# A change to a kernel

A Trainium2 kernel in Tile for eight cores. Each change is traced through the code before it is run; then its result is given, and at the end why.

## The inputs

From the reference program:

~~~python
kernel_name = 'mk_early_fusion_d1_tok_img768_r4_19c204'
~~~

The reference program's inputs, by name, type and shape, before any split over the cores:

~~~text
x: bfloat16 [16, 3, 96, 96]
txt: bfloat16 [16, 77, 192]
L0_tok_proj_w: bfloat16 [192, 768]
L0_tok_proj_b: bfloat16 [192]
L0_attn_w_qkv: bfloat16 [192, 576]
L0_attn_b_qkv: bfloat16 [576]
L0_attn_scale: bfloat16 [12]
L0_attn_w_proj: bfloat16 [192, 192]
L0_attn_b_proj: bfloat16 [192]
L0_ffn_posembed: bfloat16 [16, 192]
L0_ffn_pos_w: bfloat16 [192, 192]
L0_ffn_pos_b: bfloat16 [192]
L0_ffn_gate_w: bfloat16 [192, 192]
L0_ffn_gate_b: bfloat16 [192]
L0_ffn_eg_w: bfloat16 [16, 96, 192]
L0_ffn_eu_w: bfloat16 [16, 96, 192]
L0_ffn_ed_w: bfloat16 [16, 192, 192]
L0_ffn_sg_w: bfloat16 [192, 384]
L0_ffn_su_w: bfloat16 [192, 384]
L0_ffn_sd_w: bfloat16 [384, 192]
L0_ffn_ln_g: bfloat16 [192]
L0_ffn_ln_b: bfloat16 [192]
L0_ffn_m1_w: bfloat16 [192, 192]
L0_ffn_m1_b: bfloat16 [192]
L0_ffn_m2_w: bfloat16 [192, 192]
L0_ffn_m2_b: bfloat16 [192]
~~~

## The kernel

This version passes the check below. Parts that the changes do not touch are left out, as marked.

~~~python
import concourse.bass as bass
from concourse import mybir
A = mybir.AluOpType
F = mybir.ActivationFunctionType
X = mybir.AxisListType.X
f32 = mybir.dt.float32
bf = mybir.dt.bfloat16
h16 = mybir.dt.float16
i32 = mybir.dt.int32
PSUM = bass.MemoryType.PSUM
# ... lines 11 to 19 stand in the diff
    steps = []
    p = 1
    while p < n:
        k = p
        while k >= 1:
            comps = []
            for j in range(k % p, n - k, 2 * k):
                for i in range(k):
                    a, b = i + j, i + j + k
                    g = a // (2 * p)
                    if g == b // (2 * p) and b < real and g * 2 * p + p < real:
                        comps.append((a, b))
            steps.append((k, comps))
            k //= 2
        p *= 2
    need = set(range(keep))
    out = []
    for k, c in reversed(steps):
        cc = [(a, b, a in need, b in need) for a, b in c if a in need or b in need]
        for a, b, _, _ in cc:
            need |= {a, b}
# ... lines 41 to 43 left out
def patterns(idx):
    idx = sorted(idx)
    runs = []
    for x in idx:
        if runs and runs[-1][0] + runs[-1][1] == x:
            runs[-1][1] += 1
        else:
            runs.append([x, 1])
    res = []
    i = 0
    while i < len(runs):
        s, l = runs[i]
        st, c = 0, 1
        if i + 1 < len(runs) and runs[i + 1][1] == l:
            st = runs[i + 1][0] - s
            c = 2
            while i + c < len(runs) and runs[i + c][1] == l and runs[i + c][0] - runs[i + c - 1][0] == st:
                c += 1
        res.append([s, st, c, l])
        i += c
    out = []
    i = 0
    while i < len(res):
        s, st, c, l = res[i]
        m, big = 1, 0
        while i + m < len(res) and res[i + m][1:] == [st, c, l] and (m == 1 or res[i + m][0] - res[i + m - 1][0] == big):
            if m == 1:
                big = res[i + 1][0] - s
            m += 1
        out.append((s, big, m, st, c, l))
        i += m
    return out
def wire_ap(base, pat, shift, T):
    s, big, m, st, c, l = pat
    dims = [list(base.ap[0])]
    if m > 1:
        dims.append([big * T, m])
    if c > 1:
        dims.append([st * T, c])
    dims.append([1, l * T])
    return bass.AP(tensor=base.tensor, offset=base.offset + (s + shift) * T, ap=dims)
def lin_ap(base, pat, start, T):
    s, big, m, st, c, l = pat
    dims = [list(base.ap[0])]
    if m > 1:
        dims.append([c * l * T, m])
    if c > 1:
        dims.append([l * T, c])
    dims.append([1, l * T])
# ... lines 93 to 98 stand in the diff
    ins = {k: v[tuple(slice(None) for _ in v.shape)] for k, v in ins.items()}
    V, S, G, PE = nc.vector, nc.scalar, nc.gpsimd, nc.tensor
    g = lambda n: ins["L0_ffn_" + n]
    at = lambda n: ins["L0_attn_" + n]
    out = outs[0][:, :, :]
    es = contextlib.ExitStack()
    with es:
        es.enter_context(nc.allow_low_precision(reason="fp16 activations"))
        cp = es.enter_context(tc.tile_pool(name="const", bufs=1))
        wk = es.enter_context(tc.tile_pool(name="work", bufs=2))
        def kload(name, ap, nf, bias=None, eng=nc.sync):
            t = cp.tile([97 if bias is not None else 96, 2, nf], bf, name=name)
            eng.dma_start(out=t[0:96], in_=ap.rearrange("(c k) n -> k c n", k=96))
            if bias is not None:
                eng.dma_start(out=t[96:97, 1, :], in_=bias.unsqueeze(0))
            return t
        xim = [cp.tile([48, 6, 96], bf, name=f"xim{b}") for b in range(2)]
        txt = [cp.tile([77, 192], bf, name=f"txt{b}") for b in range(2)]
        pw = cp.tile([96, 2, 768], bf, name="pw")
        nc.sync.dma_start(out=pw[:], in_=ins["L0_tok_proj_w"].rearrange("(c e) k -> e c k", e=96))
        for b in range(2):
# ... lines 120 to 131 left out
        gw = kload("gw", g("gate_w"), 192)
        gb = cp.tile([1, 192], bf, name="gb")
        nc.sync.dma_start(out=gb[:], in_=g("gate_b").unsqueeze(0))
        wp = kload("wp", at("w_proj"), 192, at("b_proj"))
        big = cp.tile([128, 384], bf, name="big")
        G.memset(big[:], 0.0)
        G.affine_select(out=big[:, :], in_=big[:, :], compare_op=A.not_equal, fill=1.0, base=128, pattern=[[-1, 384]], channel_multiplier=1)
        ident = big[:, 128:256]
        id96 = big[0:96, 128:224]
        shiftm = big[0:77, 128 - 36:128 - 36 + NT]
        idh = cp.tile([128, 128], h16, name="idh")
        G.tensor_copy(out=idh[:], in_=ident)
        nidh = cp.tile([128, 128], h16, name="nidh")
        G.tensor_scalar(out=nidh[:], in0=ident, scalar1=-1.0, scalar2=1.0, op0=A.mult, op1=A.mult)
        id4 = cp.tile([NT, 4, NT], bf, name="id4")
        G.tensor_copy(out=id4[:], in_=big[0:NT, 128:128 + NT].unsqueeze(1).broadcast_to([NT, 4, NT]))
        maskd = cp.tile([NT, NT], bf, name="maskd")
        G.memset(maskd[:], 0.0)
        G.affine_select(out=maskd[:], in_=maskd[:], compare_op=A.not_equal, fill=-1e30, base=0, pattern=[[-1, NT]], channel_multiplier=1)
        G.memset(maskd[0:1, 0:1], 0.0)
        ones = cp.tile([NT, NT], h16, name="ones")
        G.memset(ones[:], 1.0)
        ind = cp.tile([1, NT], bf, name="ind")
        G.memset(ind[:], 0.0)
        G.memset(ind[:, 0:36], 1.0)
        mhalf = cp.tile([128, 1], f32, name="mhalf")
        G.memset(mhalf[:], -0.5)
        hm = cp.tile([96, 2, 6], f32, name="hm")
        G.memset(hm[:], 1.0)
        G.affine_select(out=hm[:], in_=hm[:], compare_op=A.is_ge, fill=0.0, base=0, pattern=[[0, 2], [-16, 6]], channel_multiplier=1)
        G.affine_select(out=hm[:], in_=hm[:], compare_op=A.is_ge, fill=0.0, base=15, pattern=[[0, 2], [16, 6]], channel_multiplier=-1)
        qm = cp.tile([96, 2, 6], f32, name="qm")
# ... lines 164 to 190 stand in the diff
        pwT = cp.tile([48, 16, 192], bf, name="pwT")
        for q in range(4):
            ps = PS([48, 4, 2, 96], bf, "pst")
            for k in range(4):
                for c in range(2):
                    PE.transpose(ps[:, k, c, :], pw[:, c, :].rearrange("e (k w) -> e k w", w=16)[:, :, 4 * q + k], id96)
            dst = pwT[:, 4 * q:4 * q + 4, :].rearrange("k a n -> k (a n)")
            src = ps[:].rearrange("k a c n -> k (a c n)")
            if q % 2:
                S.copy(out=dst, in_=src)
            else:
                V.tensor_copy(out=dst, in_=src)
        def gate_prep():
            pT = wk.tile([97, 2, 16], bf, name="pT")
            G.memset(pT[96:97], 1.0)
            ps = PS([96, 2, 16], bf, "psp")
            for c in range(2):
                PE.transpose(ps[:, c, :], pose[:, 96 * c:96 * c + 96], big[0:16, 128:144])
            V.tensor_copy(out=pT[0:96], in_=ps[:])
            pl = PS([16, 192], f32, "pl")
            PE.matmul(pl[:], lhsT=pT[0:96, 0, :], rhs=posw[0:96, 0, :], start=True, stop=False)
            PE.matmul(pl[:], lhsT=pT[:, 1, :], rhs=posw[:, 1, :], start=False, stop=True)
            mx = wk.tile([16, 1], f32, name="pmx")
            V.tensor_reduce(out=mx[:], in_=pl[:], axis=X, op=A.max, negate=True)
            pe = wk.tile([16, 192], f32, name="pe")
            sm = wk.tile([16, 1], f32, name="psm")
            S.activation(out=pe[:], in_=pl[:], func=F.Exp, bias=mx[:], accum_out=sm[:])
            V.reciprocal(out=sm[:], in_=sm[:])
            V.tensor_scalar_mul(out=pe[:], in0=pe[:], scalar1=sm[:])
            pst = PS([96, 2, 16], f32, "pst2")
            for c in range(2):
                PE.transpose(pst[:, c, :], pe[:, 96 * c:96 * c + 96], id32[0:16, 0:16])
# ... lines 223 to 229 stand in the diff
            V.tensor_tensor(out=p2[:], in0=peT[:], in1=peT[:], op=A.mult)
            bsq = wk.tile([1, 192], f32, name="bsq")
            bv = wk.tile([1, 1], f32, name="bv")
            S.activation(out=bsq[:], in_=gb[:], func=F.Square, accum_out=bv[:])
            pv = PS([1, 16], f32, "pv")
            for c in range(2):
                PE.matmul(pv[:], lhsT=vv[:, c:c + 1], rhs=p2[:, c, :], start=(c == 0), stop=(c == 1))
            ce = wk.tile([1, 16], f32, name="ce")
            V.tensor_scalar(out=ce[:], in0=pv[:], scalar1=bv[:], scalar2=0.81 / 192, op0=A.add, op1=A.mult)
# ... lines 239 to 252 stand in the diff
                PE.transpose(ps[:, c, 0:NT], src[:, 96 * c:96 * c + 96], idt[0:NT, 0:NT])
            return ps[:, :, 0:NT]
        def attention(b):
            hp = PS([NT, 192], f32, "hp")
            PE.matmul(hp[:], lhsT=shiftm, rhs=txt[b][:], start=True, stop=False)
            for w in range(16):
                PE.matmul(hp[0:36, :], lhsT=xim[b][:].rearrange("p n (m w) -> p n m w", w=16)[:, :, :, w], rhs=pwT[:, w, :], start=False, stop=False)
            PE.matmul(hp[:], lhsT=ind[:], rhs=pb[:], start=False, stop=True)
            h = wk.tile([NT, 192], f32, name="h")
            S.copy(out=h[:], in_=hp[:])
            xn = wk.tile([NT, 192], h16, name="xn")
            layernorm(h[:], xn[:], 1e-5)
            xt = xnT[b]
            S.copy(out=xt[0:96], in_=transpose2(xn, h16, idh))
            yield
            qk = PS([96, 4, NT], f32, "qk")
            for i in (2, 3, 0, 1):
                PE.matmul(qk[:, i, :], lhsT=wq[0:96, 0, 96 * i:96 * i + 96], rhs=xt[0:96, 0, :], start=True, stop=False)
                PE.matmul(qk[:, i, :], lhsT=wq[:, 1, 96 * i:96 * i + 96], rhs=xt[:, 1, :], start=False, stop=True)
            qks = wk.tile([96, 4, NT], h16, name="qks")
            S.copy(out=qks[:], in_=qk[:])
# ... lines 274 to 279 left out
            vp = PS([NT, 192], f32, "vp")
# ... lines 281 to 297 left out
                V.tensor_tensor(out=dg[:], in0=id4[:], in1=mneg[:, 4 * bk:4 * bk + 4].unsqueeze(2).broadcast_to([NT, 4, NT]), op=A.mult)
                dgs.append(dg)
            yield
            for bk in range(3):
                st = PS([NT, 4, NT], f32, "st")
                PE.matmul(st[:], lhsT=maskd[:], rhs=id4[:], start=True, stop=False)
                p = 0
                for c, h0, h1 in HS[bk]:
                    PE.matmul(st[:, p:p + h1 - h0, :], lhsT=qks[:, 2 + c, :], rhs=qe[:, c, h0:h1, :], start=False, stop=False)
                    p += h1 - h0
                PE.matmul(st[:], lhsT=ones[:], rhs=dgs[bk][:], start=False, stop=True)
                S.activation(out=PT[:, 4 * bk:4 * bk + 4, :], in_=st[:], func=F.Exp)
            o = PS([NT, 12, 17], f32, "o")
            for hh in range(12):
                PE.matmul(o[:, hh, :], lhsT=PT[:, hh, :], rhs=vaug[b][:, hh, :], start=True, stop=True)
            yield
            rd = wk.tile([NT, 12], f32, name="rd")
            V.reciprocal(out=rd[:], in_=o[:, :, 16])
            on = wk.tile([NT, 12, 16], h16, name="on")
            V.tensor_tensor(out=on[:], in0=o[:, :, 0:16], in1=rd[:].unsqueeze(2).broadcast_to([NT, 12, 16]), op=A.mult)
            S.copy(out=oT[b][0:96], in_=transpose2(on[:].rearrange("t h d -> t (h d)"), h16, idh))
# ... lines 319 to 340 stand in the diff
        nc.sync.dma_start(out=sdw[:], in_=g("sd_w").rearrange("(c k) n -> k c n", k=128))
        egu = cp.tile([96, 2, NE, 192], bf, name="egu")
        nc.sync.dma_start(out=egu[:, 0], in_=g("eg_w").rearrange("e k n -> k e n"))
        nc.sync.dma_start(out=egu[:, 1], in_=g("eu_w").rearrange("e k n -> k e n"))
        edw = cp.tile([96, NE, 2, 192], bf, name="edw")
        for c in range(2):
            nc.sync.dma_start(out=edw[:, :, c, :], in_=g("ed_w")[:, 96 * c:96 * c + 96, :].rearrange("e k n -> k e n"))
        m1 = kload("m1", g("m1_w"), 192)
        m2 = kload("m2", g("m2_w"), 192, g("m2_b"))
        cols = cp.tile([96, 3, 2], f32, name="cols")
        cols16 = cp.tile([96, 3, 2], bf, name="cols16")
# ... lines 352 to 557 stand in the diff
~~~

## The check

Each version is built for the chip and then run in the instruction-level simulator with its race detector on. The run must end, and the outputs must be finite and agree with the reference within bounds. A version can fail by a data race, a semaphore race, a deadlock, NaN or inf, wrong values, a read of memory that it has not written, or a refusal by the build. The simulator fills memory that was never written with NaN and refuses most reads of bytes that still belong to an earlier tile. Tile gives a tile its slot at its first write; tiles of one tag take their slots in the order in which the code first writes them, while other ready work may be reordered; a deadlock over slots is found when the kernel is built.

## Change 1, to the kernel above

~~~diff
--- before.py
+++ after.py
@@ -11,9 +11,12 @@
 NT = 113
 NE = 16
 ALL = ("core_a", "core_b", "hbm")
-STREAMS = [("P", 5), ("E", 7), ("D", 4)]
-f32r = mybir.dt.float32r
-EVEN = 96
+STREAMS = [("P", [("A", e) for e in range(0, 4)]), ("P", [("A", e) for e in range(4, 8)]), ("P", [("A", e) for e in range(8, 12)]),
+           ("E", [("A", e) for e in range(12, 16)]), ("E", [("B", e) for e in range(0, 4)]),
+           ("D", [("B", e) for e in range(4, 8)]), ("D", [("C", e) for e in range(0, 4)] + [("Z", 0)])]
+PEC = 0.83
+LAT = 100
+ETYPES = {"V": mybir.EngineType.DVE, "G": mybir.EngineType.Pool, "S": mybir.EngineType.Activation, "T": mybir.EngineType.PE}
 def input_shard_spec():
     return {"x": (ALL, None, None, None), "txt": (ALL, None, None)}
 def sort_steps(real=192, n=256, keep=96):
@@ -93,6 +96,95 @@
     return bass.AP(tensor=base.tensor, offset=base.offset + start * T, ap=dims)
 def pat_len(pat):
     return pat[2] * pat[4] * pat[5]
+class Plan:
+    def __init__(self, res):
+        self.ops = []
+        self.res = res
+    def add(self, eng, n, deps, fn, acq=None, rel=None, fixed=0, boost=0):
+        c = {"V": 1.0417, "G": 2.156, "S": 0.833, "T": PEC}[eng] * n + {"V": 65, "G": 52, "S": 95, "T": 12}[eng] + fixed
+        self.ops.append((eng, c, [d for d in deps if d is not None], fn, acq, rel, boost))
+        return len(self.ops) - 1
+    def order(self):
+        import heapq
+        ops = self.ops
+        n = len(ops)
+        succ = [[] for _ in range(n)]
+        indeg = [0] * n
+        for i, o in enumerate(ops):
+            for d in set(o[2]):
+                succ[d].append(i)
+                indeg[i] += 1
+        cp = [0] * n
+        for i in range(n - 1, -1, -1):
+            cp[i] = ops[i][1] + ops[i][6] + LAT + max([cp[j] for j in succ[i]], default=0)
+        free_at = dict.fromkeys("VGST", 0)
+        ready = {e: [] for e in "VGST"}
+        res = dict(self.res)
+        for i in range(n):
+            if indeg[i] == 0:
+                heapq.heappush(ready[ops[i][0]], (-cp[i], i))
+        ev, seq, now, done = [], [], 0, 0
+        while done < n:
+            for e in "VGST":
+                if free_at[e] <= now and ready[e]:
+                    held, pick = [], None
+                    while ready[e]:
+                        c = heapq.heappop(ready[e])
+                        a = ops[c[1]][4]
+                        if a and res[a] == 0:
+                            held.append(c)
+                            continue
+                        pick = c[1]
+                        break
+                    for h in held:
+                        heapq.heappush(ready[e], h)
+                    if pick is not None:
+                        if ops[pick][4]:
+                            res[ops[pick][4]] -= 1
+                        free_at[e] = now + ops[pick][1]
+                        seq.append(pick)
+                        heapq.heappush(ev, (free_at[e], 0, pick))
+            assert ev, "deadlock"
+            now, kind, i = heapq.heappop(ev)
+            if kind == 0:
+                done += 1
+                if ops[i][5]:
+                    res[ops[i][5]] += 1
+                heapq.heappush(ev, (now + LAT, 1, i))
+            else:
+                for j in succ[i]:
+                    indeg[j] -= 1
+                    if indeg[j] == 0:
+                        heapq.heappush(ready[ops[j][0]], (-cp[j], j))
+        return seq
+    def emit(self):
+        for i in self.order():
+            self.ops[i][3]()
+def chunks(idx, n):
+    res = []
+    for s0, bg, m, st, c, l in patterns(idx):
+        if m * c == 1:
+            for o in range(0, l, n):
+                res.append((s0 + o, 0, 1, 0, 1, min(n, l - o)))
+            continue
+        per = max(1, n // l)
+        if m > 1 and c <= per:
+            k = max(1, per // c)
+            for o in range(0, m, k):
+                res.append((s0 + o * bg, bg, min(k, m - o), st, c, l))
+        else:
+            for i in range(m):
+                for o in range(0, c, per):
+                    res.append((s0 + i * bg + o * st, 0, 1, st, min(per, c - o), l))
+    return res
+def flat_like(t, n, dst):
+    base = t[:, 0:n]
+    dims = [list(base.ap[0])]
+    stride = n
+    for d in list(dst.shape)[1:]:
+        stride //= d
+        dims.append([stride, d])
+    return bass.AP(tensor=base.tensor, offset=base.offset, ap=dims)
 def kernel(tc, ins, outs):
     import contextlib
     nc = tc.nc
@@ -164,27 +256,30 @@
         V.tensor_tensor(out=qm[:], in0=hm[:], in1=scl[:].rearrange("p (c h) -> p c h", c=2), op=A.mult)
         id32 = cp.tile([128, 128], f32, name="id32")
         G.tensor_copy(out=id32[:], in_=ident)
-        h2 = [cp.tile([NT, 192], f32, name=f"h2_{b}") for b in range(2)]
-        zTh = [cp.tile([96, 2, NT], h16, name=f"zTh{b}") for b in range(2)]
+        zero = cp.tile([1, 384], bf, name="zero")
+        G.memset(zero[:], 0.0)
+        h2 = [cp.tile([128, 192], f32, name=f"h2_{b}") for b in range(2)]
+        zTh = cp.tile([96, 2, 226], h16, name="zTh")
+        zT = cp.tile([97, 2, 226], f32, name="zT")
         vaug = [cp.tile([NT, 12, 17], h16, name=f"vaug{b}") for b in range(2)]
         xnT = [cp.tile([97, 2, NT], h16, name=f"xnT{b}") for b in range(2)]
         oT = [cp.tile([97, 2, NT], h16, name=f"oT{b}") for b in range(2)]
-        zT = [cp.tile([97, 2, NT], f32, name=f"zT{b}") for b in range(2)]
         for b in range(2):
             G.memset(vaug[b][:], 1.0)
             G.memset(xnT[b][96:97], 1.0)
             G.memset(oT[b][96:97], 1.0)
-            G.memset(zT[b][96:97].bitcast(f32), 1.0)
+        G.memset(zT[96:97], 1.0)
         def layernorm(src, dst, eps):
-            st = wk.tile([NT, 6], f32, name="bst")
-            mv = wk.tile([NT, 2], f32, name="bmv")
-            V.bn_stats(out=st[:], in_=src)
-            V.bn_aggr(out=mv[:], in_=st[:])
-            ve = wk.tile([NT, 1], f32, name="bve")
-            V.tensor_scalar_add(out=ve[:], in0=mv[:, 1:2], scalar1=eps)
-            rs = wk.tile([NT, 1], f32, name="brs")
-            G.tensor_tensor(out=rs[:], in0=ve[:], in1=mhalf[0:NT, :], op=A.pow)
-            V.tensor_scalar(out=dst, in0=src, scalar1=mv[:, 0:1], scalar2=rs[:], op0=A.subtract, op1=A.mult)
+            R = src.shape[0]
+            st = wk.tile([128, 6], f32, name="bst")[0:R]
+            mv = wk.tile([128, 2], f32, name="bmv")[0:R]
+            V.bn_stats(out=st, in_=src)
+            V.bn_aggr(out=mv, in_=st)
+            ve = wk.tile([128, 1], f32, name="bve")[0:R]
+            V.tensor_scalar_add(out=ve, in0=mv[:, 1:2], scalar1=eps)
+            rs = wk.tile([128, 1], f32, name="brs")[0:R]
+            G.tensor_tensor(out=rs, in0=ve, in1=mhalf[0:R, :], op=A.pow)
+            V.tensor_scalar(out=dst, in0=src, scalar1=mv[:, 0:1], scalar2=rs, op0=A.subtract, op1=A.mult)
         pa_cm = tc.tile_pool(name="psA", bufs=8, space=PSUM)
         pa = pa_cm.__enter__()
         PS = lambda shape, dt, name: pa.tile(shape, dt, name=name, tag="w")
@@ -223,7 +318,7 @@
             peT = cp.tile([96, 2, 16], f32, name="peT")
             V.tensor_copy(out=peT[:], in_=pst[:])
             vv = wk.tile([96, 2], f32, name="vvs")
-            sq = wk.tile([96, 2, 192], f32, name="gsq")
+            sq = cp.tile([96, 2, 192], f32, name="gsq")
             for c in range(2):
                 S.activation(out=sq[:, c, :], in_=gw[:, c, :], func=F.Square, accum_out=vv[:, c:c + 1])
             p2 = wk.tile([96, 2, 16], f32, name="p2")
@@ -239,14 +334,14 @@
             half = wk.tile([1, 16], f32, name="half")
             G.memset(half[:], 0.5)
             G.tensor_tensor(out=ce[:], in0=ce[:], in1=half[:], op=A.pow)
-            brow = wk.tile([1, 16, 192], f32, name="brow")
+            brow = cp.tile([1, 16, 192], f32, name="brow")
             V.tensor_tensor(out=brow[:], in0=gb[:].unsqueeze(1).broadcast_to([1, 16, 192]), in1=ce[:].unsqueeze(2).broadcast_to([1, 16, 192]), op=A.subtract)
             we = cp.tile([97, 2, 16, 192], f32, name="we")
             nc.sync.dma_start(out=we[96:97, 1], in_=brow[:])
             for e in range(16):
                 for c in range(2):
                     G.tensor_scalar(out=we[0:96, c, e, :], in0=gw[:, c, :], scalar1=peT[:, c, e:e + 1], scalar2=1.0, op0=A.mult, op1=A.mult)
-            return we
+            return we, peT
         def transpose2(src, dt, idt):
             ps = PS([96, 2, 128], dt, "ptr")
             for c in range(2):
@@ -319,22 +414,21 @@
             pp = PS([NT, 192], f32, "pp")
             PE.matmul(pp[:], lhsT=oT[b][0:96, 0, :], rhs=wp[0:96, 0, :], start=True, stop=False)
             PE.matmul(pp[:], lhsT=oT[b][:, 1, :], rhs=wp[:, 1, :], start=False, stop=True)
-            V.tensor_tensor(out=h2[b][:], in0=pp[:], in1=h[:], op=A.add)
+            V.tensor_tensor(out=h2[b][0:NT], in0=pp[:], in1=h[:], op=A.add)
             yield
             z = wk.tile([NT, 192], f32, name="z")
-            layernorm(h2[b][:], z[:], 1e-5)
+            layernorm(h2[b][0:NT], z[:], 1e-5)
             tr = transpose2(z, f32, id32)
-            S.copy(out=zT[b][0:96], in_=tr)
-            V.tensor_copy(out=zTh[b][:], in_=tr)
-            yield z
+            S.copy(out=zT[0:96, :, NT * b:NT * b + NT], in_=tr)
+            V.tensor_copy(out=zTh[:, :, NT * b:NT * b + NT], in_=tr)
+            yield
         gens = [attention(0), attention(1)]
-        zs = [None, None]
-        we = None
+        we = peT = None
         for stage in range(6):
             for b in range(2):
-                zs[b] = next(gens[b])
+                next(gens[b])
             if stage == 0:
-                we = gate_prep()
+                we, peT = gate_prep()
         sgw = kload("sgw", g("sg_w"), 384)
         suw = kload("suw", g("su_w"), 384)
         sdw = cp.tile([128, 3, 192], bf, name="sdw")
@@ -352,206 +446,283 @@
         for i, n in enumerate(("ln_g", "ln_b", "m1_b")):
             nc.sync.dma_start(out=cols16[:, i, :], in_=g(n).rearrange("(c k) -> k c", k=96))
         G.tensor_copy(out=cols[:], in_=cols16[:])
+        gwf = cp.tile([97, 2, 192], f32, name="gwf")
+        G.tensor_copy(out=gwf[0:96], in_=gw[:])
+        gb32 = cp.tile([1, 192], f32, name="gb32")
+        G.tensor_copy(out=gb32[:], in_=gb[:])
+        nc.sync.dma_start(out=gwf[96:97, 1, :], in_=gb32[:])
+        h2r = [h2[0], cp.tile([128, 192], f32, name="h2B")]
+        nc.sync.dma_start(out=h2r[0][NT:128, :], in_=h2[1][0:15, :])
+        nc.sync.dma_start(out=h2r[1][0:98, :], in_=h2[1][15:NT, :])
+        xz = cp.tile([97, 2, 16, 2], f32, name="xz")
+        G.memset(xz[96:97], 1.0)
+        for c in range(2):
+            G.tensor_tensor(out=xz[0:96, c], in0=peT[:, c, :].unsqueeze(2).broadcast_to([96, 16, 2]), in1=zT[0:96, c, 224:226].unsqueeze(1).broadcast_to([96, 16, 2]), op=A.mult)
+        zrow = {k: cp.tile([128, 192], h16, name="zrow" + k) for k in "ABC"}
+        zrow["Z"] = cp.tile([32, 192], h16, name="zrowZ")
+        zz = cp.tile([96, 2, 16, 2], h16, name="zz")
+        G.tensor_copy(out=zz[:], in_=zTh[:, :, 224:226].unsqueeze(2).broadcast_to([96, 2, 16, 2]))
+        for kind in "ABCZ":
+            ps = PS([128, 192], f32, "zrp")
+            for c in range(2):
+                dst = lambda p0, p1: ps[p0:p1, 96 * c:96 * c + 96]
+                if kind == "A":
+                    PE.matmul(dst(0, 128), lhsT=zTh[:, c, 0:128], rhs=idh[0:96, 0:96], start=True, stop=True)
+                elif kind == "B":
+                    for i in range(2):
+                        PE.matmul(dst(64 * i, 64 * i + 64), lhsT=zTh[:, c, 128:192], rhs=idh[0:96, 0:96], start=True, stop=True)
+                elif kind == "C":
+                    for i in range(4):
+                        PE.matmul(dst(32 * i, 32 * i + 32), lhsT=zTh[:, c, 192:224], rhs=idh[0:96, 0:96], start=True, stop=True)
+                else:
+                    PE.matmul(dst(0, 32), lhsT=zz[:, c].rearrange("p e t -> p (e t)"), rhs=idh[0:96, 0:96], start=True, stop=True)
+            (S.copy if kind in "AC" else V.tensor_copy)(out=zrow[kind][:], in_=ps[0:32] if kind == "Z" else ps[:])
         streams = []
+        for si, (kind, colz) in enumerate(STREAMS):
+            T = len(colz)
+            D = cp.tile([128, 192, T], f32, name=f"D{si}")
+            tmp = cp.tile([128, 96, T], f32, name=f"tmp{si}") if kind != "E" else None
+            D16 = D[:].rearrange("p w t -> p (w t)").bitcast(h16).rearrange("p (w t two) -> p w t two", t=T, two=2)
+            streams.append(dict(kind=kind, T=T, cols=colz, D=D, D16=D16, tmp=tmp, i=si))
         nk = 0
-        for b in range(2):
-            e0 = 0
-            for kind, T in STREAMS:
-                si = len(streams)
-                D = cp.tile([NT, 192, T], f32, name=f"D{si}")
-                tmp = cp.tile([NT, 96, T], f32, name=f"tmp{si}") if kind != "E" else None
-                D16 = D[:].rearrange("p w t -> p (w t)").bitcast(h16).rearrange("p (w t two) -> p w t two", t=T, two=2)
-                streams.append(dict(kind=kind, T=T, b=b, e0=e0, D=D, D16=D16, tmp=tmp, i=si))
-                e0 += T
-        for j in range(len(STREAMS)):
-            for b in range(2):
-                s = streams[b * len(STREAMS) + j]
-                T, e0, D16 = s["T"], s["e0"], s["D16"]
-                G.tensor_copy(out=D16[:, :, :, 0], in_=zs[b][:].unsqueeze(2).broadcast_to([NT, 192, T]))
-                for c in range(0, T, 2):
-                    n = min(2, T - c)
-                    e = e0 + c
-                    kp = PS([NT, 2, 192], f32, "kp")
-                    PE.matmul(kp[:, 0:n, :], lhsT=zT[b][0:96, 0, :], rhs=we[0:96, 0, e:e + n, :], start=True, stop=False)
-                    PE.matmul(kp[:, 0:n, :], lhsT=zT[b][:, 1, :], rhs=we[:, 1, e:e + n, :], start=False, stop=True)
-                    dst = D16[:, :, c:c + n, 1].rearrange("p w t -> p t w")
-                    if nk % 2:
-                        V.tensor_copy(out=dst, in_=kp[:, 0:n, :])
+        for s in streams:
+            T, D16 = s["T"], s["D16"]
+            c = 0
+            while c < T:
+                kind, e = s["cols"][c]
+                n = 1
+                while c + n < T and s["cols"][c + n] == (kind, e + n):
+                    n += 1
+                if kind == "Z":
+                    G.memset(s["D"][32:128, :, c:c + n], 0.0) if False else None
+                    for p0 in (32, 64, 96):
+                        G.memset(s["D"][p0:p0 + 32, :, c:c + n], 0.0)
+                R = 32 if kind == "Z" else 128
+                G.tensor_copy(out=D16[0:R, :, c:c + n, 0], in_=zrow[kind][:].unsqueeze(2).broadcast_to([R, 192, n]))
+                for j in range(0, n, 2):
+                    m = min(2, n - j)
+                    kp = PS([128, 2, 192], f32, "kp")
+                    if kind == "Z":
+                        for k in range(2):
+                            PE.matmul(kp[0:32, 0, :], lhsT=xz[0:96 + k, k].rearrange("p e t -> p (e t)"), rhs=gwf[0:96 + k, k, :], start=(k == 0), stop=(k == 1))
                     else:
-                        S.copy(out=dst, in_=kp[:, 0:n, :])
+                        G_ = {"A": 1, "B": 2, "C": 4}[kind]
+                        W_ = 128 // G_
+                        t0 = {"A": 0, "B": 128, "C": 192}[kind]
+                        for i in range(G_):
+                            for k in range(2):
+                                ee = e + j + (16 // G_) * i
+                                PE.matmul(kp[W_ * i:W_ * i + W_, 0:m, :], lhsT=zT[0:96 + k, k, t0:t0 + W_], rhs=we[0:96 + k, k, ee:ee + m, :], start=(k == 0), stop=(k == 1))
+                    dst = D16[0:R, :, c + j:c + j + m, 1].rearrange("p w t -> p t w")
+                    (V.tensor_copy if nk % 2 else S.copy)(out=dst, in_=kp[0:R, 0:m, :])
                     nk += 1
+                c += n
         pa_cm.__exit__(None, None, None)
         pe_ = es.enter_context(tc.tile_pool(name="psE", bufs=4, space=PSUM, reuse_waits="tile"))
         yps = es.enter_context(tc.tile_pool(name="psY", bufs=1, space=PSUM, reuse_waits="tile"))
         pw_ = es.enter_context(tc.tile_pool(name="psW", bufs=3, space=PSUM, reuse_waits="tile"))
         PW = lambda shape, dt, name: pw_.tile(shape, dt, name=name, tag="w")
-        def hv(ap):
-            a = [list(d) for d in ap.ap]
-            return ap.bitcast(h16)
-        def chunk_idx(idx, n):
-            pt = patterns(idx)
-            res = []
-            for p in pt:
-                s0, bg, m, st, c, l = p
-                if l >= n:
-                    for o in range(0, l, n):
-                        assert m * c == 1 or l <= n
-                    if m * c == 1:
-                        for o in range(0, l, n):
-                            res.append([(s0 + o, 0, 1, 0, 1, min(n, l - o))])
-                        continue
-                runs = [s0 + i * bg + j * st for i in range(m) for j in range(c)]
-                per = max(1, n // l)
-                if m > 1 and c <= per:
-                    k = max(1, per // c)
-                    for o in range(0, m, k):
-                        res.append([(s0 + o * bg, bg, min(k, m - o), st, c, l)])
-                else:
-                    for i in range(m):
-                        for o in range(0, c, per):
-                            res.append([(s0 + i * bg + o * st, 0, 1, st, min(per, c - o), l)])
-            return [q for r in res for q in r]
-        def step(s, comps, k):
+        hw = es.enter_context(tc.tile_pool(name="hid", bufs=4))
+        plan = Plan({"E": 4, "W": 3, "H": 4, "J": 2})
+        hv = lambda ap: ap.bitcast(h16)
+        def step(s, comps, k, prev):
             T = s["T"]
             base = s["D"][:].rearrange("p w t -> p (w t)")
             both_idx = [a for a, _, x, y in comps if x and y]
             both = patterns(both_idx)
             oa = patterns([a for a, _, x, y in comps if x and not y])
             ob = patterns([a for a, _, x, y in comps if y and not x])
-            pos = 0
+            cur = []
             if s["kind"] == "E":
                 pend = []
-                for pt in chunk_idx(both_idx, 256 // T):
+                for pt in chunks(both_idx, 256 // T):
                     n = pat_len(pt) * T * 2
-                    ps = pe_.tile([NT, 512], f32, name="eps", tag="e")
-                    PE.matmul(ps[:, 0:n], lhsT=idh[0:NT, 0:NT], rhs=hv(wire_ap(base, pt, 0, T)), start=True, stop=False)
-                    PE.matmul(ps[:, 0:n], lhsT=idh[0:NT, 0:NT], rhs=hv(wire_ap(base, pt, k, T)), start=False, stop=False)
-                    pend.append((pt, n, ps))
+                    box = {}
+                    def mm1(pt=pt, n=n, box=box):
+                        box["ps"] = ps = pe_.tile([128, 512], f32, name="eps", tag="e")
+                        PE.matmul(ps[:, 0:n], lhsT=idh[:], rhs=hv(wire_ap(base, pt, 0, T)), start=True, stop=False)
+                        PE.matmul(ps[:, 0:n], lhsT=idh[:], rhs=hv(wire_ap(base, pt, k, T)), start=False, stop=False)
+                    pend.append((pt, n, box, plan.add("T", 2 * n, prev, mm1, acq="E")))
+                mids = []
                 for pt in both:
-                    a, b2 = wire_ap(base, pt, 0, T), wire_ap(base, pt, k, T)
-                    V.tensor_tensor(out=a, in0=a, in1=b2, op=A.max)
-                for pt, n, ps in pend:
-                    PE.matmul(ps[:, 0:n], lhsT=nidh[0:NT, 0:NT], rhs=hv(wire_ap(base, pt, 0, T)), start=False, stop=True)
-                    dst = hv(wire_ap(base, pt, k, T))
-                    S.copy(out=dst, in_=flat_like(ps, n, dst))
+                    def mx(pt=pt):
+                        a, b2 = wire_ap(base, pt, 0, T), wire_ap(base, pt, k, T)
+                        V.tensor_tensor(out=a, in0=a, in1=b2, op=A.max)
+                    mids.append(plan.add("V", pat_len(pt) * T, prev + [p[3] for p in pend], mx))
+                for pt, n, box, p in pend:
+                    def mm2(pt=pt, n=n, box=box):
+                        PE.matmul(box["ps"][:, 0:n], lhsT=nidh[:], rhs=hv(wire_ap(base, pt, 0, T)), start=False, stop=True)
+                    def ev(pt=pt, n=n, box=box):
+                        dst = hv(wire_ap(base, pt, k, T))
+                        S.copy(out=dst, in_=flat_like(box["ps"], n, dst))
+                    q = plan.add("T", n, mids + [p], mm2)
+                    cur.append(plan.add("S", n, [q], ev, rel="E"))
             else:
                 tb = s["tmp"][:].rearrange("p w t -> p (w t)")
+                pos = 0
                 for pt in both:
                     a, b2, t = wire_ap(base, pt, 0, T), wire_ap(base, pt, k, T), lin_ap(tb, pt, pos, T)
+                    n = pat_len(pt) * T
                     pos += pat_len(pt)
+                    mx = lambda o, a=a, b2=b2, op=A.max: V.tensor_tensor(out=o, in0=a, in1=b2, op=op)
                     if s["kind"] == "P":
-                        G.tensor_tensor(out=t.bitcast(i32), in0=a.bitcast(i32), in1=b2.bitcast(i32), op=A.add)
-                        V.tensor_tensor(out=a, in0=a, in1=b2, op=A.max)
-                        G.tensor_tensor(out=b2.bitcast(i32), in0=t.bitcast(i32), in1=a.bitcast(i32), op=A.subtract)
+                        x = plan.add("G", n, prev, lambda a=a, b2=b2, t=t: G.tensor_tensor(out=t.bitcast(i32), in0=a.bitcast(i32), in1=b2.bitcast(i32), op=A.add))
+                        y = plan.add("V", n, prev + [x], lambda mx=mx, a=a: mx(a))
+                        cur.append(plan.add("G", n, [y], lambda a=a, b2=b2, t=t: G.tensor_tensor(out=b2.bitcast(i32), in0=t.bitcast(i32), in1=a.bitcast(i32), op=A.subtract)))
                     else:
-                        V.tensor_tensor(out=t, in0=a, in1=b2, op=A.max)
-                        V.tensor_tensor(out=b2, in0=a, in1=b2, op=A.min)
-                        S.copy(out=a, in_=t)
-            for pt in oa:
-                a, b2 = wire_ap(base, pt, 0, T), wire_ap(base, pt, k, T)
-                V.tensor_tensor(out=a, in0=a, in1=b2, op=A.max)
-            for pt in ob:
-                a, b2 = wire_ap(base, pt, 0, T), wire_ap(base, pt, k, T)
-                V.tensor_tensor(out=b2, in0=a, in1=b2, op=A.min)
-        def flat_like(ps, n, dst):
-            base = ps[:, 0:n]
-            shp = list(dst.shape)[1:]
-            dims = [list(base.ap[0])]
-            stride = n
-            for d in shp:
-                stride //= d
-                dims.append([stride, d])
-            return bass.AP(tensor=base.tensor, offset=base.offset, ap=dims)
-        zero = cp.tile([1, 384], bf, name="zero")
-        G.memset(zero[:], 0.0)
-        Y = yps.tile([NT, 2, 192], f32, name="Y")
-        def ymm(b, lhsT, rhs):
-            PE.matmul(Y[:, b, :], lhsT=lhsT, rhs=rhs, start=False, stop=False, skip_group_check=True)
+                        x = plan.add("V", n, prev, lambda mx=mx, t=t: mx(t))
+                        y = plan.add("V", n, prev + [x], lambda mx=mx, b2=b2: mx(b2, op=A.min))
+                        cur += [y, plan.add("S", n, [x, y], lambda a=a, t=t: S.copy(out=a, in_=t))]
+            for pts, sh, op in ((oa, 0, A.max), (ob, k, A.min)):
+                for pt in pts:
+                    def one(pt=pt, sh=sh, op=op):
+                        V.tensor_tensor(out=wire_ap(base, pt, sh, T), in0=wire_ap(base, pt, 0, T), in1=wire_ap(base, pt, k, T), op=op)
+                    cur.append(plan.add("V", pat_len(pt) * T, prev, one))
+            return cur
+        Y = yps.tile([128, 2, 192], f32, name="Y")
+        vTA = cp.tile([96, 16, 128], bf, name="vTA")
+        vTB = cp.tile([96, 16, 98], bf, name="vTB")
+        def ymm(part, lhsT, rhs):
+            PE.matmul(Y[0:128 if part == 0 else 98, part, :], lhsT=lhsT, rhs=rhs, start=False, stop=False, skip_group_check=True)
         def yflat(start, stop):
-            PE.matmul(Y[:].rearrange("t b n -> t (b n)"), lhsT=zero[:, 0:NT], rhs=zero[:], start=start, stop=stop, skip_group_check=True)
-        def shared():
-            yflat(True, False)
-            for b in range(2):
-                sl = wk.tile([128, 3, NT], f32, name="sl")
-                hid = wk.tile([128, 3, NT], h16, name="shid")
-                gp = PW([128, 3, NT], f32, "sgp")
-                up = PW([128, 3, NT], f32, "sup")
-                for t, w in ((gp, sgw), (up, suw)):
+            PE.matmul(Y[:].rearrange("t b n -> t (b n)"), lhsT=zero[:, 0:128], rhs=zero[:], start=start, stop=stop, skip_group_check=True)
+        PARTS = ((0, 128), (128, 98))
+        yops = []
+        y0 = plan.add("T", 384, [], lambda: yflat(True, False))
+        def shared(part):
+            t0, n = PARTS[part]
+            bx = {}
+            def up_mm(key, w):
+                def f():
+                    t = bx[key] = PW([128, 3, 128], f32, "s" + key)
                     for i in range(3):
                         for c in range(2):
-                            PE.matmul(t[:, i, :], lhsT=w[:, c, 128 * i:128 * i + 128], rhs=zTh[b][:, c, :], start=(c == 0), stop=(c == 1))
-                S.activation(out=sl[:], in_=gp[:], func=F.Silu)
-                V.tensor_tensor(out=hid[:], in0=up[:], in1=sl[:], op=A.mult)
+                            PE.matmul(t[:, i, 0:n], lhsT=w[:, c, 128 * i:128 * i + 128], rhs=zTh[:, c, t0:t0 + n], start=(c == 0), stop=(c == 1))
+                return f
+            def silu():
+                bx["sl"] = hw.tile([128, 3, 128], f32, name="sl")
+                S.activation(out=bx["sl"][:, :, 0:n], in_=bx["g"][:, :, 0:n], func=F.Silu)
+            def mul():
+                bx["h"] = hw.tile([128, 3, 128], h16, name="shid")
+                V.tensor_tensor(out=bx["h"][:, :, 0:n], in0=bx["u"][:, :, 0:n], in1=bx["sl"][:, :, 0:n], op=A.mult)
+            def dn():
                 for i in range(3):
-                    ymm(b, hid[:, i, :], sdw[:, i, :])
-        def post1(s):
-            b, T, K, si = s["b"], s["T"], s["D16"], s["i"]
-            vv = wk.tile([NT, T, 96], bf, name="vv")
-            ex = wk.tile([NT, T, 96], f32, name="ex")
-            sm = wk.tile([NT, T], f32, name="sm")
-            nm = wk.tile([NT, T], f32, name="nm")
-            V.tensor_scalar_mul(out=nm[:], in0=K[:, 0, :, 1], scalar1=-1.0)
+                    ymm(part, bx["h"][:, i, 0:n], sdw[:, i, :])
+            a = plan.add("T", 6 * n, [], up_mm("g", sgw), acq="W")
+            b = plan.add("T", 6 * n, [a], up_mm("u", suw), acq="W")
+            c = plan.add("S", 3 * n, [a], silu, rel="W")
+            d = plan.add("V", 3 * n, [b, c], mul, rel="W", fixed=60)
+            yops.append(plan.add("T", 3 * 192, [d, y0], dn, boost=3000))
+        def post1(s, prev):
+            T, K = s["T"], s["D16"]
+            bx = {}
+            def neg():
+                for nm, sh, dt in (("vv", [128, T, 96], bf), ("ex", [128, T, 96], h16), ("sm", [128, T], f32), ("nm", [128, T], f32)):
+                    bx[nm] = cp.tile(sh, dt, name=f"{nm}{s['i']}")
+                V.tensor_scalar_mul(out=bx["nm"][:], in0=K[:, 0, :, 1], scalar1=-1.0)
+            a = plan.add("V", T, prev, neg)
+            es_ = []
             for c in range(T):
-                S.activation(out=ex[:, c, :], in_=K[:, 0:96, c, 1], func=F.Exp, bias=nm[:, c:c + 1], accum_out=sm[:, c:c + 1])
-            V.reciprocal(out=sm[:], in_=sm[:])
-            for c in range(T):
-                V.scalar_tensor_tensor(out=vv[:, c, :], in0=ex[:, c, :], scalar=sm[:, c:c + 1], in1=K[:, 0:96, c, 0], op0=A.mult, op1=A.mult)
-            vp = PW([96, T, 128], bf, "vp")
-            for c in range(T):
-                PE.transpose(vp[:, c, 0:NT], vv[:, c, :], big[0:NT, 128:128 + NT])
-            vT = cp.tile([96, T, NT], bf, name=f"vT{si}")
-            S.copy(out=vT[:], in_=vp[:, :, 0:NT])
-            s["vT"] = vT
-        def post2(s):
-            b, T = s["b"], s["T"]
-            for c in range(T):
-                e = s["e0"] + c
-                gu = PW([96, 4, NT], f32, "gu")
+                es_.append(plan.add("S", 96, [a], lambda c=c: S.activation(out=bx["ex"][:, c, :], in_=K[:, 0:96, c, 1], func=F.Exp, bias=bx["nm"][:, c:c + 1], accum_out=bx["sm"][:, c:c + 1]), fixed=190))
+            r = plan.add("V", 8 * T, es_, lambda: V.reciprocal(out=bx["sm"][:], in_=bx["sm"][:]))
+            ms = [plan.add("V", 96, [r], lambda c=c: V.scalar_tensor_tensor(out=bx["vv"][:, c, :], in0=bx["ex"][:, c, :], scalar=bx["sm"][:, c:c + 1], in1=K[:, 0:96, c, 0], op0=A.mult, op1=A.mult)) for c in range(T)]
+            def tr():
+                bx["vp"] = vp = PW([96, T, 128], bf, "vp")
+                for c in range(T):
+                    PE.transpose(vp[:, c, :], bx["vv"][:, c, :], ident)
+            t = plan.add("T", 128 * T, ms, tr, acq="W")
+            c = 0
+            groups = []
+            while c < T:
+                kind, e = s["cols"][c]
+                n = 1
+                while c + n < T and s["cols"][c + n] == (kind, e + n):
+                    n += 1
+                groups.append((kind, e, c, n))
+                c += n
+            for gi, (kind, e, c, n) in enumerate(groups):
+                def ev(kind=kind, e=e, c=c, n=n):
+                    vp = bx["vp"]
+                    if kind == "A":
+                        S.copy(out=vTA[:, e:e + n, :], in_=vp[:, c:c + n, :])
+                    elif kind in "BC":
+                        q, w, t0 = (2, 64, 0) if kind == "B" else (4, 32, 64)
+                        for i in range(q):
+                            ee = e + i * (16 // q)
+                            S.copy(out=vTB[:, ee:ee + n, t0:t0 + w], in_=vp[:, c:c + n, w * i:w * i + w])
+                    else:
+                        S.copy(out=vTB[:, :, 96:98], in_=vp[:, c, 0:32].rearrange("p (e t) -> p e t", t=2))
+                o = plan.add("S", 128 * n, [t], ev, rel="W" if gi == len(groups) - 1 else None, fixed=0 if kind in "AZ" else 200)
+                for i in range(n):
+                    done.setdefault((kind, e + i), o)
+        done = {}
+        def post2(part, e):
+            n = PARTS[part][1]
+            src = vTA if part == 0 else vTB
+            deps = [done["A", e]] if part == 0 else [done["B", e % 8], done["C", e % 4], done["Z", 0]]
+            bx = {}
+            def up():
+                bx["gu"] = gu = PW([96, 4, 128], f32, "gu")
                 for i in range(4):
-                    PE.matmul(gu[:, i, :], lhsT=egu[:, i // 2, e, 96 * (i % 2):96 * (i % 2) + 96], rhs=s["vT"][:, c, :], start=True, stop=True)
-                sl = wk.tile([96, 2, NT], f32, name="esl")
-                S.activation(out=sl[:], in_=gu[:, 0:2, :], func=F.Silu)
-                hid = wk.tile([96, 2, NT], bf, name="ehid")
-                V.tensor_tensor(out=hid[:], in0=gu[:, 2:4, :], in1=sl[:], op=A.mult)
+                    PE.matmul(gu[:, i, 0:n], lhsT=egu[:, i // 2, e, 96 * (i % 2):96 * (i % 2) + 96], rhs=src[:, e, :], start=True, stop=True)
+            def silu():
+                bx["sl"] = hw.tile([96, 2, 128], f32, name="esl")
+                S.activation(out=bx["sl"][:, :, 0:n], in_=bx["gu"][:, 0:2, 0:n], func=F.Silu)
+            def mul():
+                bx["h"] = hw.tile([96, 2, 128], bf, name="ehid")
+                V.tensor_tensor(out=bx["h"][:, :, 0:n], in0=bx["gu"][:, 2:4, 0:n], in1=bx["sl"][:, :, 0:n], op=A.mult)
+            def dn():
                 for i in range(2):
-                    ymm(b, hid[:, i, :], edw[:, e, i, :])
-        order = [streams[b * len(STREAMS) + j] for j in range(len(STREAMS)) for b in range(2)]
+                    ymm(part, bx["h"][:, i, 0:n], edw[:, e, i, :])
+            a = plan.add("T", 4 * n, deps, up, acq="W")
+            b = plan.add("S", 2 * n, [a, silu_gate], silu, acq="H")
+            c = plan.add("V", 2 * n, [b], mul, rel="W", fixed=60)
+            yops.append(plan.add("T", 2 * 192, [c, y0], dn, rel="H", boost=3000))
         SS = sort_steps()
-        for s in order:
+        for s in streams:
+            prev = []
             for k, comps in SS:
-                step(s, comps, k)
-            post1(s)
-        shared()
-        for s in order:
-            post2(s)
-        yflat(False, True)
-        fin = cp.tile([NT, 2, 192], bf, name="fin")
-        for b in range(2):
-            yn = wk.tile([NT, 192], h16, name="yn")
-            layernorm(Y[:, b, :], yn[:], 1e-6)
+                prev = step(s, comps, k, prev)
+            post1(s, prev)
+        silu_gate = plan.add("T", 1, list(set(done.values())), lambda: None)
+        for part in range(2):
+            shared(part)
+        for part in range(2):
+            for e in range(NE):
+                post2(part, e)
+        plan.add("T", 384, yops, lambda: yflat(False, True))
+        with tc.manual_schedule(engines=set(ETYPES.values())):
+            plan.emit()
+        fin = [cp.tile([128, 192], bf, name=f"fin{p}") for p in range(2)]
+        for p in range(2):
+            n = PARTS[p][1]
+            yn = wk.tile([128, 192], h16, name="yn")
+            layernorm(Y[0:n, p, :], yn[0:n], 1e-6)
             ps = PW([96, 2, 128], h16, "ptr2")
             for c in range(2):
-                PE.transpose(ps[:, c, 0:NT], yn[:, 96 * c:96 * c + 96], idh[0:NT, 0:NT])
-            ynT = wk.tile([96, 2, NT], h16, name="ynT")
-            aT = wk.tile([97, 2, NT], h16, name="aT")
+                PE.transpose(ps[:, c, 0:n], yn[0:n, 96 * c:96 * c + 96], idh[0:n, 0:n])
+            ynT = wk.tile([96, 2, 128], h16, name="ynT")
+            aT = wk.tile([97, 2, 128], h16, name="aT")
             G.memset(aT[96:97], 1.0)
             for c in range(2):
-                S.activation(out=ynT[:, c, :], in_=ps[:, c, 0:NT], func=F.Identity, scale=cols[:, 0, c:c + 1], bias=cols[:, 1, c:c + 1])
-            ap_ = PW([96, 2, NT], f32, "aps")
+                S.activation(out=ynT[:, c, 0:n], in_=ps[:, c, 0:n], func=F.Identity, scale=cols[:, 0, c:c + 1], bias=cols[:, 1, c:c + 1])
+            ap_ = PW([96, 2, 128], f32, "aps")
             for i in range(2):
                 for c in range(2):
-                    PE.matmul(ap_[:, i, :], lhsT=m1[:, c, 96 * i:96 * i + 96], rhs=ynT[:, c, :], start=(c == 0), stop=(c == 1))
-                S.activation(out=aT[0:96, i, :], in_=ap_[:, i, :], func=F.Silu, bias=cols[:, 2, i:i + 1])
-            op = PW([NT, 192], f32, "op")
-            PE.matmul(op[:], lhsT=aT[0:96, 0, :], rhs=m2[0:96, 0, :], start=True, stop=False)
-            PE.matmul(op[:], lhsT=aT[:, 1, :], rhs=m2[:, 1, :], start=False, stop=True)
-            V.tensor_tensor(out=fin[:, b, :], in0=op[:], in1=h2[b][:], op=A.add)
-        every = cp.tile([NT, 8, 384], bf, name="every")
+                    PE.matmul(ap_[:, i, 0:n], lhsT=m1[:, c, 96 * i:96 * i + 96], rhs=ynT[:, c, 0:n], start=(c == 0), stop=(c == 1))
+                S.activation(out=aT[0:96, i, 0:n], in_=ap_[:, i, 0:n], func=F.Silu, bias=cols[:, 2, i:i + 1])
+            op = PW([128, 192], f32, "op")
+            PE.matmul(op[0:n], lhsT=aT[0:96, 0, 0:n], rhs=m2[0:96, 0, :], start=True, stop=False)
+            PE.matmul(op[0:n], lhsT=aT[:, 1, 0:n], rhs=m2[:, 1, :], start=False, stop=True)
+            V.tensor_tensor(out=fin[p][0:n], in0=op[0:n], in1=h2r[p][0:n], op=A.add)
+        G.memset(fin[1][96:128, :], 0.0) if False else None
+        every = cp.tile([128, 8, 2, 192], bf, name="every")
         with tc.collective(replica_groups=[list(range(8))], shared_outs=[every[:]], sems=1) as cc:
             (recv,) = cc.sems
-            cc.remote_dma_broadcast_einops(every[:], fin[:].rearrange("p b d -> p (b d)"), remote_sem=recv, repeat="R p f -> S p R f")
-            cc.wait_inc(recv, 16, acquire=[every[:]])
-        ov = out.rearrange("(r i) t d -> t r i d", i=2)
-        ev = every[:].rearrange("p r (i d) -> p r i d", i=2)
-        nc.sync.dma_start(out=ov[0:112], in_=ev[0:112])
-        nc.scalar.dma_start(out=ov[112:113], in_=ev[112:113])
+            cc.remote_dma_broadcast_einops(every[:, :, 0, :], fin[0][:], remote_sem=recv, repeat="R p f -> S p R f")
+            cc.remote_dma_broadcast_einops(every[0:98, :, 1, :], fin[1][0:98, :], remote_sem=recv, repeat="R p f -> S p R f")
+            cc.wait_inc(recv, 32, acquire=[every[:]])
+        of = out.flatten_outer_dims().rearrange("(r t) d -> t r d", r=8)
+        nc.sync.dma_start(out=of[0:128], in_=every[:, :, 0, :])
+        nc.scalar.dma_start(out=of[128:224], in_=every[0:96, :, 1, :])
+        nc.sync.dma_start(out=of[224:226], in_=every[96:98, :, 1, :])
~~~

### Trace

1. Hunks in order.
 - Constants: `STREAMS` becomes seven packed streams (3 "P", 2 "E", 2 "D"). `PEC`, `LAT` and `ETYPES` are new.
 - `Plan`, `chunks` and `flat_like`: a list scheduler with counted resources, run in Python at build.
 - Constant tiles: `zT`/`zTh` become one [.., 2, 226] tile each, `h2` has 128 rows, `layernorm` takes row counts.
 - Gate: `gsq` and `brow` move to `cp`; `peT` is returned.
 - Attention writes slices of `zT`, `zTh` and `h2`.
 - Fill: `gwf`, `h2r`, `xz`, `zrow`, and packed `kp` matmuls.
 - Pools: psE 4, psY 1, psW 3 banks, plus SBUF pool "hid" with 4 buffers. Steps, `shared`, `post1` and `post2` now add to the plan.
 - Tail: two parts of 128 and 98 rows, two broadcasts, a wait of 32, three output DMAs.

2. Rows: are all tokens covered? 2 x 113 = 226 = 128 + 98. `h2r[0][NT:128]` takes rows 0:15 of batch 1, and `h2r[1][0:98]` takes rows 15:113. `gwf`, 97 partitions: 0:96 comes from `G.tensor_copy(out=gwf[0:96], in_=gw[:])`, and row 96 of chunk 1 from the DMA. Chunk 0 is read only as `0:96 + k` with k=0. `zT[96:97]` and `xz[96:97]` are memset. Every one of these reads has a writer.

3. Packing: "A" uses one block of 128, "B" two of 64, "C" four of 32, at starts 0/32/64/96. The "C" block i holds expert `e + 4*i`, and `ev` writes it back at `e + i * (16 // q)`. "Z" has 16 experts x 2 tokens = 32 rows; `memset` clears rows 32..127 of that column. Each `kp` group's start clears only the quadrants it writes, and groups run one after another. The layout is consistent.

4. PSUM: 4 + 1 + 3 = 8 banks. `Y` is 2 x 192 x 4 = 1536 bytes, `gu` is 4 x 128 x 4 = 2048, and `vp` with T=5 in bf16 is 1280. All fit one bank. `yflat(True, False)` starts the bank over all four quadrants; every `ymm` depends on `y0`, and the closing `yflat` on all `yops`.

5. Resource counts: `Plan({"E": 4, "W": 3, "H": 4, "J": 2})`. An op with `acq` is held while the count is zero, and the count returns when the op with `rel` ends. For "E": each step's chunk matmuls all acquire before the max, and the release is in `ev`. With 256 // 4 = 64 wires a chunk, k=p=1 has 96 pairs and takes 2 chunks; p=4, k=1 (m=24, c=3) gives 21 + 3 groups, also 2. Two streams at 2 each need 4, which is the count. The sampled steps fit; the others were not enumerated.

6. "W" at the start: `shared(0)` and `shared(1)` take W for g and u. The g copy is released by `silu`, which depends only on a; the u copy by `mul`. With g0, g1, u0 holding three, both silus run and return two, so u1 gets one. This closes.

7. "W" later: does any holder wait on something that itself needs W?
 - `post2`: `a = plan.add("T", 4 * n, deps, up, acq="W")` with `deps = [done["A", e]]` for part 0, so it is ready as soon as the one stream holding expert e is evacuated.
 - Its W returns at `c = plan.add("V", 2 * n, [b], mul, rel="W", fixed=60)`, and b is `plan.add("S", 2 * n, [a, silu_gate], silu, acq="H")`.
 - `silu_gate = plan.add("T", 1, list(set(done.values())), lambda: None)` waits for the evacuations of all seven streams.
 - Each evacuation follows `t = plan.add("T", 128 * T, ms, tr, acq="W")`.
 So three `up` ops taken before the last `tr` hold all of W until a gate that needs that `tr`. The cycle exists in the graph.

8. Is it reached in the deterministic order? Every A stream unlocks four `up` ops at once. `order()` takes any ready op on a free engine: a lower `cp` loses to a ready op of higher `cp`, but nothing reserves a W for a `tr` that is not yet ready. PE has work in the sort only for the two E streams, and each of their steps waits on V and S between its matmuls, so PE has gaps.

9. How far apart are the seven `tr` ops? From one A stream's `tr` (128*4*0.83 + 12 = 437) through LAT 100, its `ev` (about 522) and LAT 100, the first `up` can start about 1160 units later. Each `up` costs 4*128*0.83 + 12 = 437, so the third starts about 2030 after the `tr`, if PE is free. To escape, every other `tr` must begin inside roughly that window.
 Each four-column stream's exponentials cost 4 x (96*0.833 + 95 + 190) = 1460 on S alone. Even if all seven sorts ended together, S needs about 10,600 for 29 of them, and ties go to the lower index, thus stream by stream. The sorts do not end together either. A P comparator spends two Pool ops at 2.156 per element; with three P streams that is 12.9 units, against about 9.4 on V for all streams and 10 on PE for both E streams. Stream 3 ("E", experts A12..15) can therefore finish clearly before the P streams, and its four `up` ops take three W.

10. Could the A streams all come last, with the others done? There are four A streams (0, 1, 2, 3). Four sets of exponentials on S still spread over about 4400, beyond 2030, and the three P streams are separated by their Pool ops besides. After the third `up`, W is 0: later `tr` ops are pushed back by `if a and res[a] == 0`, the silus never become ready, the remaining events drain, and `assert ev, "deadlock"` fires with `done < n`. This happens in `plan.emit()` before any planned op is issued.

11. Remaining places. Two broadcasts of 16 give the 32 waited on, on one semaphore; only the full total is awaited. The output rows 128 + 96 + 2 = 226 match. `every[98:128, :, 1]` is not read by the printed DMAs. `tc.manual_schedule` is not explained by the printed lines.

12. Weighing: the W cycle through `silu_gate` is met at build, in a fixed order, and the estimate leaves little room to avoid it. The exact scheduler order was not enumerated, so some chance of escape remains. Forecast: the build stops on a deadlock over W.

Verdict before the run: it deadlocks (chance of passing: 9 in 100).

### Result

The version passed the check.

## Why change 1 passed

A near version deadlocked:

~~~text
concourse.bass_interp.DeadlockException: Deadlock detected!
Tile ehid_2417 (needed by I-2418, InstTensorTensor from kernel.py::673) is waiting for a slot of tag 'ehid' (without tag= or offset=, a tile's tag is its name) of pool 'hid' (bufs=4); all of that tag's slots are held by ehid_2381, ehid_2388, ehid_2402, ehid_2408.
Tile gu_2426 (needed by I-2427, InstMatmult from kernel.py::667) is waiting for a slot of tag 'w' of pool 'psW' (bufs=3); all of that tag's slots are held by gu_2397, gu_2412, gu_2419.
If the tiles on a line above must be live at the same time, raise bufs= for their tag or give some of them another tag.
[cut]
~~~

From that version to this one:

~~~diff
--- before.py
+++ after.py
@@ -101,7 +101,7 @@
         self.ops = []
         self.res = res
-    def add(self, eng, n, deps, fn, acq=None, rel=None, fixed=0):
+    def add(self, eng, n, deps, fn, acq=None, rel=None, fixed=0, boost=0):
         c = {"V": 1.0417, "G": 2.156, "S": 0.833, "T": PEC}[eng] * n + {"V": 65, "G": 52, "S": 95, "T": 12}[eng] + fixed
-        self.ops.append((eng, c, [d for d in deps if d is not None], fn, acq, rel))
+        self.ops.append((eng, c, [d for d in deps if d is not None], fn, acq, rel, boost))
         return len(self.ops) - 1
     def order(self):
@@ -117,5 +117,5 @@
         cp = [0] * n
         for i in range(n - 1, -1, -1):
-            cp[i] = ops[i][1] + LAT + max([cp[j] for j in succ[i]], default=0)
+            cp[i] = ops[i][1] + ops[i][6] + LAT + max([cp[j] for j in succ[i]], default=0)
         free_at = dict.fromkeys("VGST", 0)
         ready = {e: [] for e in "VGST"}
@@ -524,5 +524,5 @@
         PW = lambda shape, dt, name: pw_.tile(shape, dt, name=name, tag="w")
         hw = es.enter_context(tc.tile_pool(name="hid", bufs=4))
-        plan = Plan({"E": 4, "W": 3, "X": 3})
+        plan = Plan({"E": 4, "W": 3, "H": 4, "J": 2})
         hv = lambda ap: ap.bitcast(h16)
         def step(s, comps, k, prev):
@@ -613,5 +613,5 @@
             c = plan.add("S", 3 * n, [a], silu, rel="W")
             d = plan.add("V", 3 * n, [b, c], mul, rel="W", fixed=60)
-            yops.append(plan.add("T", 3 * 192, [d, y0], dn))
+            yops.append(plan.add("T", 3 * 192, [d, y0], dn, boost=3000))
         def post1(s, prev):
             T, K = s["T"], s["D16"]
@@ -676,7 +676,7 @@
                     ymm(part, bx["h"][:, i, 0:n], edw[:, e, i, :])
             a = plan.add("T", 4 * n, deps, up, acq="W")
-            b = plan.add("S", 2 * n, [a, silu_gate], silu)
+            b = plan.add("S", 2 * n, [a, silu_gate], silu, acq="H")
             c = plan.add("V", 2 * n, [b], mul, rel="W", fixed=60)
-            yops.append(plan.add("T", 2 * 192, [c, y0], dn))
+            yops.append(plan.add("T", 2 * 192, [c, y0], dn, rel="H", boost=3000))
         SS = sort_steps()
         for s in streams:
~~~

The place where the near version broke is the "hid" pool. Each expert hidden tile takes one of four "ehid" slots at `mul` and gives it up only after `dn`, a later PE operation.

The near version did not count those slots. Its message shows `ehid_2417` waiting while four ehid tiles hold the tag, and `gu_2426` waiting while three gu tiles hold "w". The likely cycle is this: the `mul` operations that would free gu have no ehid slot, and the `dn` matmuls that would free one stand behind the blocked `up` in the planned PE order. The message does not print the `dn` instructions.

This version adds `"H": 4`, taken by `silu` (`acq="H"`) and returned by `dn` (`rel="H"`). `order()` skips a fifth `silu` until a `dn` has been placed and has ended, so four buffers suffice. `boost=3000` does not put a `dn` ahead of an `up`: `cp` carries it back to every ancestor, and each planned operation but the closing `yflat` is a `dn` or leads to one, so all of them rise by the same 3000. `"X"` and `"J"` are used by no operation, so by the code the count over H is the change that acts; it was not run without the boost.

The `silu_gate` cycle over W exists in the graph, but the planner's `assert ev, "deadlock"` did not fire. The near version already had the gate and got as far as Tile's slot check. The rule comes from the code and the message: a planned order must not put the operation that frees a slot behind work that waits, directly or through other operations, for that slot; counting each pool tag whose slots can run out is one way to keep to this.

On a chip. No chip run of this version is shown, and a pass in the simulator leaves that open.

The trace in hindsight. Step 9 went wrong, and steps 10 and 12 rest on it. It let an A stream's `ev` start one LAT after its `tr`, so that three `up` operations held W about 2030 later. But `order()` picks the largest `cp`, and an exponential on S has the reciprocal, products, `tr` and `ev` still after it. It therefore beats a waiting `ev`, and so delays the `up` operations while exponentials are ready. After the last exponential, on four-column streams with free engines, its `tr` is about 1060 away (100 + 98 + 100 + 4 x 165 + 100), while a delayed `ev` and two `up` operations put the third `up` near 1500. This hand estimate is not run, and it is only the likely escape; the stagger between streams was assumed, not scheduled.

Step 5 quoted `"H": 4` and then checked only "E". No step compared `acq="H"` and `rel="H"` with `bufs=4` of "hid", the place where the near version broke.

To carry over. Where a hand-made scheduler fixes the issue order, match each pool tag whose slots can run out with a counted resource from its first write to its last read, and follow the scheduler's priorities before calling a cycle in the graph reached.
